# A change to a kernel

A Trainium2 kernel in Tile for eight cores. Each change is traced through the code before it is run; then its result is given, and at the end why.

## The inputs

From the reference program:

~~~python
kernel_name = 'mk_early_fusion_d1_tok_img768_r4_5a510f'
~~~

The reference program's inputs, by name, type and shape, before any split over the cores:

~~~text
x: bfloat16 [32, 3, 96, 96]
txt: bfloat16 [32, 77, 192]
L0_tok_offset_w: bfloat16 [512, 3, 16, 16]
L0_tok_offset_b: bfloat16 [512]
L0_tok_dconv_w: bfloat16 [192, 3, 16, 16]
L0_tok_bn_gamma: bfloat16 [192]
L0_tok_bn_beta: bfloat16 [192]
L0_attn_W_qkv: bfloat16 [192, 576]
L0_attn_b_qkv: bfloat16 [576]
L0_ffn_slots: bfloat16 [64, 192]
L0_ffn_scale: bfloat16 [64]
L0_ffn_fc1_weight: bfloat16 [64, 192, 768]
L0_ffn_fc1_bias: bfloat16 [64, 768]
L0_ffn_fc2_weight: bfloat16 [64, 768, 192]
L0_ffn_fc2_bias: bfloat16 [64, 192]
L0_ffn_norm_weight: bfloat16 [192]
~~~

## The kernel

This version passes the check below. Parts that the changes do not touch are left out, as marked.

~~~python
import numpy as np
import ml_dtypes
import concourse.bass as bass
from concourse import mybir
from concourse.libnrt import PhysicalAddress
from concourse.replica_groups import get_dma_mask_from_physical, logical_to_physical_core_id
BF = mybir.dt.bfloat16
F32 = mybir.dt.float32
I32 = mybir.dt.int32
ACT = mybir.ActivationFunctionType
ALU = mybir.AluOpType
AX = mybir.AxisListType
ENG = mybir.EngineType
GROUPS = [list(range(8))]
CORES = ("core_a", "core_b", "hbm")
NB = 4
R = 2
XP = 100
TXT = 77
WP = 96
IMG = 36
T = IMG + TXT
D = 192
D1 = D + 1
EPS = 1e-5
LOGEXP = "natural_log_exp_and_others"
GELU = "gelu_and_others"
def input_shard_spec():
    return {
        "x": (CORES, None, None, None),
        "txt": (CORES, None, None),
        "L0_ffn_fc1_weight": (CORES, None, None),
        "L0_ffn_fc1_bias": (CORES, None),
        "L0_ffn_fc2_weight": (CORES, None, None),
        "L0_ffn_fc2_bias": (CORES, None),
    }
C_ID, C_SEL, C_NSEL, C_MASK, C_PERM = 0, 128, 224, 320, 320 + T
C_END = C_PERM + T + 1
def _constants():
    real = np.array([(i % 6) * 6 + 2 * (i // 6 % 3) + i // 18 for i in range(IMG)] + list(range(IMG, T)))
    t, s = real[:, None], real[None, :]
    mask = np.where(s >= t, np.float32(0.99) ** np.maximum(s - t, 0).astype(np.float32), 0.0) / np.sqrt(np.float32(D))
    c = np.zeros((128, C_END), dtype=np.float32)
# ... lines 44 to 52 left out
def kernel(tc, ins, outs):
    nc = tc.nc
    V, S, P, G = nc.vector, nc.scalar, nc.tensor, nc.gpsimd
# ... lines 56 to 58 left out
    with tc.tile_pool(name="sb", bufs=1) as sb, \
            tc.tile_pool(name="wk", bufs=4) as wk, \
            tc.tile_pool(name="ps", bufs=1, space=bass.MemoryType.PSUM) as ps, \
            tc.tile_pool(name="hbm", bufs=1, space=bass.MemoryType.DRAM) as hbm, \
            tc.manual_schedule(engines={ENG.Activation, ENG.DVE, ENG.PE, ENG.SP, ENG.Pool}):
        def bank(n=512, dt=F32, parts=128, name="t"):
            return ps.tile([parts, n], dt, name=name, tag="t", bufs=3)
        def one(tag, n=512, parts=128):
            return ps.tile([parts, n], F32, name=tag, tag=tag)
        st = sb.tile([WP, 3, 768], BF, name="st")
# ... lines 69 to 71 left out
        zt = sb.tile([128, 512], BF, name="zt")
        V.memset(zt[:], 0.0)
        cst = sb.tile([128, C_END], BF, name="cst")
        ow = sb.tile([128, 4, 768], BF, name="ow")
        owd = [ins["L0_tok_offset_w"][i * 256:(i + 1) * 256].rearrange("(q o) c h w -> o q (c h w)", q=2) for i in range(2)]
        nc.sync.dma_start(out=ow[:, 0:2, :], in_=owd[0])
        nc.scalar.dma_start(out=cst[:, 0:C_NSEL], in_=consts_d[:, 0:C_NSEL])
        ident = cst[:, 0:128]
# ... lines 80 to 83 left out
        for b in range(NB):
            eng = (nc.sync, nc.scalar)[b % 2]
            p0 = b * 24
            xb = x[b].rearrange("c h w -> c (h w)")
# ... lines 88 to 91 left out
        G.dma_start(out=st[23:WP:24, :, 0:576], in_=xe[:, :, 90 * 96:96 * 96])
        nc.sync.dma_start(out=ow[:, 2:4, :], in_=owd[1])
        S.preload_act_table_set(LOGEXP)
        owT = sb.tile([97, 8, 512], BF, name="owT")
        nc.sync.dma_start(out=cst[:, C_NSEL:], in_=consts_d[:, C_NSEL:])
        nc.sync.dma_start(out=owT[96:97, 0, :], in_=ins["L0_tok_offset_b"].rearrange("(a n) -> a n", a=1))
        ofz = sb.tile([128, 4, 6, WP], BF, name="ofz")
        G.memset(ofz[:], 0.0)
        txs = sb.tile([TXT, NB, D], BF, name="txs")
        nc.sync.dma_start(out=txs[:], in_=txt.rearrange("b t d -> t b d"))
        dw = sb.tile([96, 2, 768], BF, name="dw")
        nc.sync.dma_start(out=dw[:], in_=ins["L0_tok_dconv_w"].rearrange("(h o) c y x -> o h (c y x)", h=2))
        wq = sb.tile([97, 2, 577], BF, name="wq")
        G.memset(wq[96:97, 1, :], 0.0)
        nc.sync.dma_start(out=wq[:96, :, 0:576], in_=ins["L0_attn_W_qkv"].rearrange("(h p) n -> p h n", h=2))
        nc.sync.dma_start(out=wq[96:97, 0, 0:576], in_=ins["L0_attn_b_qkv"].rearrange("(a n) -> a n", a=1))
        htok = sb.tile([T, NB, D1], BF, name="htok")
        gb = sb.tile([96, 2, 2], BF, name="gb")
        nc.sync.dma_start(out=gb[:, 0, :], in_=ins["L0_tok_bn_gamma"].rearrange("(h p) -> p h", h=2))
        nc.sync.dma_start(out=gb[:, 1, :], in_=ins["L0_tok_bn_beta"].rearrange("(h p) -> p h", h=2))
        nw = sb.tile([T, D], BF, name="nw")
        nc.sync.dma_start(out=nw[:], in_=ins["L0_ffn_norm_weight"].rearrange("(a n) -> a n", a=1).to_broadcast([T, D]))
        b2 = sb.tile([8, D], BF, name="b2")
        nc.sync.dma_start(out=b2[:], in_=ins["L0_ffn_fc2_bias"][:, :])
        w1 = sb.tile([97, 8, 2, 768], BF, name="w1")
        w2 = sb.tile([128, 8, 6, D], BF, name="w2")
        nc.sync.dma_start(out=w1[96:97, :, 0, :], in_=ins["L0_ffn_fc1_bias"].rearrange("(a s) n -> a s n", a=1))
        for s in range(8):
            nc.sync.dma_start(out=w1[:96, s], in_=ins["L0_ffn_fc1_weight"][s].rearrange("(h p) o -> p h o", h=2))
        for s in range(8):
            nc.sync.dma_start(out=w2[:, s], in_=ins["L0_ffn_fc2_weight"][s].rearrange("(j p) o -> p j o", j=6))
        epsv = sb.tile([128, 10], F32, name="epsv")
        eps_at = {}
        def const(val):
            if val not in eps_at:
                eps_at[val] = len(eps_at)
                V.memset(epsv[:, eps_at[val]:eps_at[val] + 1], val)
            return eps_at[val]
        SQ = float(np.sqrt(192.0))
        for val in (0.0, -1.0, EPS, EPS * EPS / (1 + EPS), D * EPS, float(np.log(SQ)), -float(np.log(SQ)), 1e-30):
            const(val)
        def rsqrt(dst, src, eps, np_, gain=1.0):
            i, g = const(eps), const(0.0 if gain == 1.0 else float(np.log(gain)))
            S.activation(dst, src, ACT.Ln, bias=epsv[:np_, i:i + 1])
            S.activation(dst, dst, ACT.Exp, scale=-0.5, bias=epsv[:np_, g:g + 1])
        def keep_warm(n, cols=512, tag="sacc0"):
            w = one(tag) if tag else bank()
            for _ in range(n):
                P.matmul(w[:, 0:cols], zt[:, 0:128], zt[:, 0:cols], start=True, stop=True, skip_group_check=True)
        ones = sb.tile([T, 128], BF, name="ones")
        V.memset(ones[:], 1.0)
        onef = sb.tile([128, 1], F32, name="onef")
        V.memset(onef[:], 1.0)
        XD = sb.tile([WP, 8, 3, XP], BF, name="XD")
        YD = sb.tile([WP, 7, 3, XP], BF, name="YD")
        XY = sb.tile([WP, 7, 3, XP], BF, name="XY")
        for t_ in (XD, YD):
            f = t_[:].rearrange("p r c w -> p (r c) w")
            V.memset(f[:, :, 0:R], 0.0)
            V.memset(f[:, :, R + 95:XP], 0.0)
        xT = sb.tile([97, 6, 2, 4, 24], BF, name="xT")
        G.memset(xT[96:97, :, 0, 0, :], 1.0)
        slots = sb.tile([64, D], BF, name="slots")
        G.dma_start(out=slots[:], in_=ins["L0_ffn_slots"][:, :])
        sscale = sb.tile([64, 1], BF, name="sscale")
        G.dma_start(out=sscale[:], in_=ins["L0_ffn_scale"].rearrange("(s a) -> s a", a=1))
        dwr = sb.tile([96, 2, 832], BF, name="dwr")
        V.memset(dwr[:, :, 0:64], 0.0)
        xh = sb.tile([97, 2, NB, T], BF, name="xh")
        V.memset(xh[96:97, 0], 1.0)
        yr = sb.tile([97, 8, 2, 8, NB], BF, name="yr")
        V.memset(yr[96:97, :, 0], 1.0)
        wT = sb.tile([128, 16, D], BF, name="wT")
        V.memset(wT[:, 8:16], 0.0)
        qT = sb.tile([96, 2, NB, T], BF, name="qT")
        kT = sb.tile([96, 2, NB, T], BF, name="kT")
        s1 = sb.tile([TXT, 2, NB], F32, name="s1")
        v1 = sb.tile([TXT, NB], F32, name="v1")
        g1 = sb.tile([TXT, NB], F32, name="g1")
        n1 = sb.tile([TXT, NB], F32, name="n1")
        junk = sb.tile([T, D], BF, name="junk")
        xt1 = sb.tile([TXT, NB, D], BF, name="xt1")
        ssq = sb.tile([64, 1], F32, name="ssq")
        sj = sb.tile([64, D], BF, name="sj")
        sl = sb.tile([64, D], BF, name="sl")
        slT = sb.tile([96, 2, 64], BF, name="slT")
        nm = sb.tile([TXT, NB], F32, name="nm")
        txc = sb.tile([TXT, NB, D1], BF, name="txc", tag="owr")
        wm = sb.tile([97, 2], F32, name="wm")
        b2T = sb.tile([128, 2, 8], BF, name="b2T")
        nws = sb.tile([T, D], BF, name="nws")
        def conv_weights():
            for h in range(2):
                G.tensor_copy(dwr[:, h, 64:].rearrange("o (y c x) -> o y c x", c=3, y=16),
                              dw[:, h].rearrange("o (c y x) -> o y c x", c=3, y=16))
            starts = [64 + q * 192 for q in range(4)] + [128 + q * 192 for q in range(4)] + [j * 192 for j in range(5)]
            pts = []
            for k0, k1 in ((0, 5), (5, 8), (8, 13)):
                pts.append(bank(1024, BF))
                for k in range(k0, k1):
                    n = min(128, 832 - starts[k])
                    for h in range(2):
                        o0 = (k - k0) * 192 + h * 96
                        P.transpose(pts[-1][:n, o0:o0 + 96], dwr[:, h, starts[k]:starts[k] + n], ident[:96, :96])
            return pts
        def conv_weights_out(pts):
            wTf = wT[:].rearrange("p k o -> p (k o)")
            S.copy(wTf[:, 0:960], pts[0][:, 0:960])
            S.copy(wTf[:, 960:1536], pts[1][:, 0:576])
            S.copy(wTf[0:64, 1536:2304], pts[2][0:64, 192:960])
            S.copy(wTf[64:128, 2304:3072], pts[2][64:128, 0:768])
        def text_stats(b):
            S.activation(junk[:TXT], txs[:, b], ACT.Square, accum_out=s1[:, 1, b:b + 1])
            S.activation(junk[:TXT], txs[:, b], ACT.Copy, accum_out=s1[:, 0, b:b + 1])
        def text_var():
            V.tensor_scalar(nm[:], s1[:, 0], -1.0 / D, None, op0=ALU.mult)
            V.tensor_mul(v1[:], nm[:], nm[:])
            V.scalar_tensor_tensor(v1[:], s1[:, 1], 1.0 / D, v1[:], op0=ALU.mult, op1=ALU.subtract)
            V.tensor_scalar(ssq[:], ssq[:], 1e-10, None, op0=ALU.max)
        def text_rstd():
            rsqrt(g1[:], v1[:], EPS, TXT)
            rsqrt(ssq[:], ssq[:], 0.0, 64)
        def text_bias():
            V.tensor_mul(n1[:], nm[:], g1[:])
            V.tensor_mul(ssq[:], ssq[:], sscale[:])
        def text_norm():
            for b in range(NB):
                S.activation(xt1[:, b], txs[:, b], ACT.Identity, scale=g1[:, b:b + 1], bias=n1[:, b:b + 1])
            S.activation(sl[:], slots[:], ACT.Copy, scale=ssq[:])
            S.mul(nws[:], nw[:], float((1.0 + EPS) ** -0.5))
        def text_centre():
            for b in range(NB):
                S.activation(txc[:, b, 0:D], txs[:, b], ACT.Identity, bias=nm[:, b:b + 1])
            S.mul(txc[:, :, D], nm[:], -1.0)
            nc.sync.dma_start(out=htok[IMG:T], in_=txc[:])
        def centre_v():
            wv = wq[:, :, 384:576]
            V.tensor_reduce(wm[:], wv, axis=AX.X, op=ALU.add)
            V.tensor_scalar(wm[:], wm[:], 1.0 / D, None, op0=ALU.mult)
            V.tensor_sub(wv, wv, wm[:].unsqueeze(2).to_broadcast([97, 2, D]))
            V.tensor_copy(wq[:, :, 576], wm[:])
        def text_transpose():
            pt = bank(1024, BF)
            for h in range(2):
                for b in range(NB):
                    o0 = (h * NB + b) * 78
                    P.transpose(pt[:96, o0:o0 + TXT], xt1[:, b, h * 96:(h + 1) * 96], ident[:TXT, :TXT])
            pu = bank(1024, BF)
            for h in range(2):
                P.transpose(pu[:96, h * 64:h * 64 + 64], sl[:, h * 96:(h + 1) * 96], ident[:64, :64])
            P.transpose(pu[:, 128:136], b2[:, 0:128], ident[:8, :8])
            P.transpose(pu[:, 136:144], b2[:, 64:192], ident[:8, :8])
            return pt, pu
        def text_out(pt, pu):
            S.copy(xh[:96, :, :, IMG:T], pt[:96, 0:8 * 78].rearrange("p (h b t) -> p h b t", h=2, b=NB)[:, :, :, 0:TXT])
            S.copy(slT[:].rearrange("p h s -> p (h s)"), pu[:96, 0:128])
            S.copy(b2T[:].rearrange("p i s -> p (i s)"), pu[:, 128:144])
        def text_qk(which):
            dst = (qT, kT)[which]
            pqs = []
            for h in range(2):
                pqs.append(one(("off0", "sacc2")[h], NB * TXT, 96) if which else bank(NB * TXT, parts=96))
                for c in range(2):
                    kk = 97 - c
                    o0 = which * D + h * 96
                    P.matmul(pqs[h][:], wq[:kk, c, o0:o0 + 96], xh[:kk, c, :, IMG:T], start=c == 0, stop=c == 1)
            def out_copy(copy):
                for h in range(2):
                    copy(dst[:, h, :, IMG:T], pqs[h][:].rearrange("p (b t) -> p b t", b=NB))
            return out_copy
        keep_warm(5, tag=None)
        owr = sb.tile([128, 4, 768], BF, name="owr", tag="owr")
        owp = {}
        def transpose_weights(o):
            V.tensor_copy(owr[:, o].rearrange("o (y c x) -> o y c x", c=3, y=16),
                          ow[:, o].rearrange("o (c y x) -> o y c x", c=3, y=16))
            owp[o] = bank(1024, BF) if o > 1 else ps.tile([128, 1024], BF, name="owp%d" % o, tag="off%d" % o)
            for k in range(8):
                P.transpose(owp[o][:96, k * 128:(k + 1) * 128], owr[:, o, k * 96:(k + 1) * 96], ident)
        def offset_weights(o):
            (V.tensor_copy if o % 2 else S.copy)(owT[:96, :, o * 128:(o + 1) * 128],
                                                 owp[o][:96, :].rearrange("p (k o) -> p k o", k=8))
        for o in range(2):
            transpose_weights(o)
        def spread(t4):
            return t4[:].rearrange("p w h (y c x) -> p (h y) c w x", y=2, c=3)
        def win(t, r0, c0):
            return t[:, r0:r0 + 4, :, c0:c0 + 96].rearrange("p y c (w x) -> p y c w x", w=6)
        xacc = [one("sacc%d" % i) for i in range(3)]
        def patches_out(pr):
            flat = pr[:].rearrange("p w h n -> p (w h n)")
            for i in range(12):
                n = min(128, 1152 - i * 96)
                o0 = (i % 4) * 96
                P.matmul(xacc[i // 4][:n, o0:o0 + 96], flat[:, i * 96:i * 96 + n], sel, start=True, stop=True,
                         skip_group_check=True)
        sacc = []
        def accumulate(pr, first, last, m, blocks=range(9)):
            flat = pr[:].rearrange("p w h n -> p (w h n)")
            for i in blocks:
                o0 = (i % 5) * 96
                P.matmul(sacc[i // 5][:, o0:o0 + 96], flat[:, i * 128:(i + 1) * 128], m,
                         start=first and i % 5 == 0, stop=last, skip_group_check=True)
        pr0 = sb.tile([WP, 6, 2, 96], BF, name="pr0")
# ... lines 296 to 302 left out
        patches_out(pr0)
        keep_warm(2, tag=None)
        for i in (1, 0, 2):
            (V.tensor_copy if i == 1 else S.copy)(
                xT[:96, 2 * i:2 * i + 2].rearrange("p a b c d -> p (a b c d)"), xacc[i][:96, 0:384])
        offp = []
        d = sb.tile([WP, 2, 384], BF, name="d")
        def offsets_out(qo, first=True, last=True):
            for wo in range(6):
                i = (qo * 6 + wo) * WP
                n = min(128, 24 * WP - i)
                P.matmul(offp[wo // 4][:n, (wo % 4) * 128:(wo % 4 + 1) * 128],
                         ofz[:].rearrange("p a w n -> p (a w n)")[:, i:i + n], ident,
                         start=first and qo == 0 and wo % 4 == 0, stop=last and qo == 3, skip_group_check=True)
        def offsets_in(qo):
            pt = bank(144)
            k = 0
            for q in range(4):
                for kh in range(2):
                    kk = 97 if k == 0 else 96
                    P.matmul(pt[:], owT[:kk, k, qo * 128:(qo + 1) * 128], xT[:kk, :, kh, q, :],
                             start=k == 0, stop=k == 7)
                    k += 1
            return (ofz[:, qo].rearrange("p w (b h q) -> p w h b q", b=4, h=6)[:, :, :, :, qo],
                    pt[:].rearrange("p (w h b) -> p w h b", w=6, h=6))
        taken = offsets_in(0)
        S.copy(*taken)
        transpose_weights(2)
        transpose_weights(3)
        V.tensor_sub(XD[:, :, :, R:R + 95].rearrange("p r c w -> p c r w"), stv[:, :, :, 1:96], stv[:, :, :, 0:95])
        V.tensor_copy(XD[:, :, :, R - 1:R].rearrange("p r c w -> p c r w"), stv[:, :, :, 0:1])
        V.tensor_scalar(XD[:, :, :, R + 95:R + 96].rearrange("p r c w -> p c r w"), stv[:, :, :, 95:96], -1.0, None, op0=ALU.mult)
        offset_weights(2)
        offset_weights(3)
        V.tensor_sub(XY[:, :, :, 0:XP - 1], XD[:, 1:8, :, 0:XP - 1], XD[:, 0:7, :, 0:XP - 1])
        centre_v()
        offp += [one("off0"), one("off1")]
        for qo in range(4):
            if qo < 3:
                taken = offsets_in(qo + 1)
            offsets_out(qo)
            if qo < 3:
                S.copy(*taken)
        sacc += [one("sacc0"), one("sacc1")]
        accumulate(pr0, True, False, sel)
        cw = conv_weights()
        keep_warm(2, tag="sacc2")
        text_stats(0)
        dv = d[:].rearrange("p y (k w j) -> p y k w j", k=4, w=6)
        for yx in range(2):
            S.copy(dv[:, yx, :, 0:4], offp[0][:WP, 0:512].rearrange("p (w k j y) -> p y k w j", w=4, k=4, j=16)[:, yx])
            V.tensor_copy(dv[:, yx, :, 4:6], offp[1][:WP, 0:256].rearrange("p (w k j y) -> p y k w j", w=2, k=4, j=16)[:, yx])
        rp = sb.tile([WP, 4, 2, 384], BF, name="rp")
        V.tensor_scalar(rp[:, 0], d[:], 0.0, 1.0, op0=ALU.max, op1=ALU.min)
        V.tensor_scalar(rp[:, 1], d[:], 0.0, -1.0, op0=ALU.min, op1=ALU.max)
        m1 = const(-1.0)
        S.activation(rp[:, 2], d[:], ACT.Relu, bias=epsv[:WP, m1:m1 + 1])
        S.activation(rp[:, 3], d[:], ACT.Relu, scale=-1.0, bias=epsv[:WP, m1:m1 + 1])
        far = sb.tile([WP, 2], F32, name="far")
        both = sb.tile([WP, 2, 384], BF, name="both")
        bjunk = sb.tile([WP, 2, 384], BF, name="bjunk")
        bprod = sb.tile([WP, 384], BF, name="bprod")
        def far_flags():
            S.activation(both[:], d[:], ACT.Abs)
            S.activation(both[:], both[:], ACT.Relu, bias=epsv[:WP, m1:m1 + 1])
            S.activation(bjunk[:], both[:], ACT.Relu, bias=epsv[:WP, m1:m1 + 1], accum_out=far[:, 1:2])
        def far_both():
            V.tensor_mul(bprod[:], both[:, 0], both[:, 1])
            S.activation(bjunk[:, 0], bprod[:], ACT.Copy, accum_out=far[:, 0:1])
        fs = sb.tile([1, 2], F32, name="fs")
        fi = sb.tile([1, 1], I32, name="fi")
        def far_sum():
            farp.append(bank(2, parts=1))
            P.matmul(farp[0][:], onef[:WP], far[:], start=True, stop=True)
        def far_level():
            V.tensor_scalar(fs[:], farp[0][:], 0.0, None, op0=ALU.is_gt)
            V.scalar_tensor_tensor(fi[:], fs[:, 1:2], 2.0, fs[:, 0:1], op0=ALU.mult, op1=ALU.add)
        farp, levels = [], []
        def load_level():
            levels.append(nc.values_load(fi[0:1, 0:1], min_val=0, max_val=3))
        def text_rest():
            for b in (1, 2, 3):
                text_stats(b)
            S.activation(sj[:], slots[:], ACT.Square, accum_out=ssq[:])
        gaps = {0: far_flags, 1: text_rest, 3: far_both, 4: lambda: conv_weights_out(cw),
                7: lambda: (text_var(), text_rstd()), 10: far_sum, 11: far_level, 12: lambda: (text_bias(), text_norm(), load_level())}
        shift = [0, -1, 1, -2]
        wgt = sb.tile([WP, 4, 4, 384], BF, name="wgt")
        def cross(i, j):
            return win(XY, R + shift[i], R + shift[j]), wgt[:, i, j, :], (i == 3) != (j == 3)
        def weights(i, j0, j1):
            V.tensor_mul(wgt[:, i, j0:j1], rp[:, j0:j1, 1, :], rp[:, i, 0, :].unsqueeze(1).to_broadcast([WP, j1 - j0, 384]))
        def spread_weights(w):
            return w.rearrange("p (k w x) -> p k w x", k=4, w=6).unsqueeze(2).to_broadcast([WP, 4, 3, 6, 16])
        def product(eng, term, name, half=None):
            img, w, neg = term
            pr = wk.tile([WP, 6, 2, 96], BF, name=name, bufs=2 if eng is G else 4)
            wb = spread_weights(w)
            if half is None:
                eng.tensor_mul(spread(pr), img, wb)
            else:
                eng.tensor_mul(spread(pr)[:, 0:2], img[:, 0:2], wb[:, 0:2])
                half.tensor_mul(spread(pr)[:, 2:4], img[:, 2:4], wb[:, 2:4])
            return pr, nsel if neg else sel
        xs_ = [(win(XD, R, R + shift[j]), rp[:, j, 1, :], j == 3) for j in range(4)]
        ys_ = [(win(YD, R + shift[j], R), rp[:, j, 0, :], j == 3) for j in range(4)]
        on_pool = [(None, ys_[1]), (None, ys_[2]), (None, ys_[3]), (1, cross(1, 2)), (1, cross(1, 3)), (2, cross(2, 1))]
        have = {None}
        on_vec = [xs_[0], xs_[1], ys_[0], (0, 0, 4), cross(0, 0), cross(0, 1), (1, 0, 4), xs_[2], xs_[3], cross(0, 2), cross(0, 3),
                  (2, 0, 2), cross(1, 0), cross(1, 1), (3, 0, 2), cross(2, 0), cross(3, 0), cross(3, 1)]
        tv, tp, n = 0.0, 0.0, 0
        pooled = []
        def feed_pool(count):
            nonlocal tp
            for _ in range(count):
                tp += 2.45
                pooled.append((tp, product(G, on_pool.pop(0)[1], "prp")))
        def drain_pool(now):
            while pooled and pooled[0][0] <= now:
                pr, m = pooled.pop(0)[1]
                accumulate(pr, False, False, m)
        feed_pool(2)
        for item in on_vec:
            if len(item) == 3 and isinstance(item[0], int):
                weights(*item)
                have.add(item[0])
                tv += 0.9
                continue
# ... lines 431 to 443 left out
        def far_samples():
            fb = sb.tile([WP, 6144], F32, name="fb", tag="og")
# ... lines 446 to 457 left out
            for yx in range(2):
                V.tensor_copy(d3[:, yx, :, 0:4], offp[0][:WP, 0:512].rearrange("p (w k j y) -> p y k w j", w=4, k=4, j=16)[:, yx])
                V.tensor_copy(d3[:, yx, :, 4:6], offp[1][:WP, 0:256].rearrange("p (w k j y) -> p y k w j", w=2, k=4, j=16)[:, yx])
            V.tensor_scalar(d32, d32, 97.0, -97.0, op0=ALU.min, op1=ALU.max)
            top = sb.tile([WP, 1], F32, name="top")
            topb = sb.tile([WP, 1], BF, name="topb")
            V.tensor_reduce(top[:], d32.rearrange("p y n -> p (y n)"), axis=AX.X, op=ALU.max, apply_absolute_value=True)
            V.tensor_copy(topb[:], top[:])
            pt = bank(WP, parts=1)
            P.matmul(pt[:], topb[:], ident[:WP, :WP], start=True, stop=True)
            mf = sb.tile([1, 1], F32, name="mf")
            mi = sb.tile([1, 1], I32, name="mi")
            mb_ = sb.tile([1, 1], BF, name="mb_")
            ms = sb.tile([WP, 1], F32, name="ms")
            V.tensor_reduce(mf[:], pt[:], axis=AX.X, op=ALU.max)
            V.tensor_scalar(mf[:], mf[:], 2.5, 97.0, op0=ALU.add, op1=ALU.min)
            V.tensor_copy(mi[:], mf[:])
# ... lines 475 to 479 left out
            FP, PW = 97, 290
            FN = 112640
            xpad = hbm.tile([12, FN], BF, name="xpad")
            xi = xpad[:, FP * PW:FP * PW + 96 * PW].rearrange("c (h w) -> c h w", w=PW)[:, :, FP:FP + 96]
            wide = xpad[:].rearrange("c n -> (c n)").rearrange("(p n) -> p n", p=128)
            for n0 in range(0, 10560, 512):
                n1_ = min(10560, n0 + 512)
                nc.sync.dma_start(out=wide[:, n0:n1_], in_=zt[:, 0:n1_ - n0])
            nc.sync.dma_start(out=xi, in_=x.rearrange("b c h w -> (b c) h w"))
            wn = wgt[:].rearrange("p i j n -> p (i j n)")
            V.memset(wn, 0.0)
            V.memset(acc, 0.0)
            V.tensor_scalar(cur[:, 0], d32[:, 0], ms[:], None, op0=ALU.add)
            span = reach * 2 + 1
            with tc.For_i(0, span, 1) as i:
                V.scalar_tensor_tensor(hat[:, 0], cur[:, 0], -1.0, cur[:, 0], op0=ALU.mult, op1=ALU.max)
                V.tensor_scalar(hat[:, 0], hat[:, 0], -1.0, 1.0, op0=ALU.mult, op1=ALU.add)
                V.tensor_scalar(cur[:, 0], cur[:, 0], -1.0, None, op0=ALU.add)
                V.tensor_scalar(cur[:, 1], d32[:, 1], ms[:], None, op0=ALU.add)
                with tc.For_i(0, span, 1) as j:
                    at = (i + FP - reach) * PW + (j + FP - reach)
                    for b in range(NB):
                        nc.sync.dma_start(
                            out=wn[b * 24:b * 24 + 24, 0:3480].rearrange("p (c f) -> p c f", c=3),
                            in_=xpad[b * 3:b * 3 + 3, bass.ds(at, 96 * PW)].rearrange("c (p f) -> p c f", p=24))
                    V.scalar_tensor_tensor(hat[:, 1], cur[:, 1], -1.0, cur[:, 1], op0=ALU.mult, op1=ALU.max)
                    V.tensor_scalar(hat[:, 1], hat[:, 1], -1.0, 1.0, op0=ALU.mult, op1=ALU.add)
                    V.tensor_scalar(cur[:, 1], cur[:, 1], -1.0, None, op0=ALU.add)
                    V.tensor_scalar(hat[:, 1], hat[:, 1], 0.0, None, op0=ALU.max)
                    V.scalar_tensor_tensor(hat[:, 1], hat[:, 0], 0.0, hat[:, 1], op0=ALU.max, op1=ALU.mult)
                    V.tensor_mul(tmp.rearrange("p w h (y c x) -> p (h y) c w x", y=2, c=3),
                                 wn[:, 0:3480].rearrange("p (c r w) -> p r c w", c=3, r=4)[:, :, :, 0:96].rearrange(
                                     "p r c (w x) -> p r c w x", w=6),
                                 hat[:, 1].rearrange("p (k w x) -> p k w x", k=4, w=6).unsqueeze(2).to_broadcast([WP, 4, 3, 6, 16]))
                    V.tensor_add(acc, acc, tmp)
            pr = wk.tile([WP, 6, 2, 96], BF, name="pr")
            V.tensor_copy(pr[:], acc)
            accumulate(pr, True, True, sel)
        level = levels[0]
        with tc.If(level > 0, preferred_fallthrough_block=True) as corners:
            for i in (2, 3):
                weights(i, 2, 4)
            late, m = product(G, cross(2, 2), "prp", V)
            for i, j in ((2, 3), (3, 2)):
                pr, mj = product(V, cross(i, j), "pr")
                accumulate(pr, False, False, mj)
            pr = wk.tile([WP, 6, 2, 96], BF, name="pr")
            img, w, neg = cross(3, 3)
            assert not neg
            wb = spread_weights(w)
            accumulate(late, False, False, m)
            for w0, w1_ in ((0, 4), (4, 6)):
                V.tensor_mul(spread(pr)[:, :, :, w0:w1_], img[:, :, :, w0:w1_], wb[:, :, :, w0:w1_])
                accumulate(pr, False, True, sel, range(w0 * 3 // 2, w1_ * 3 // 2))
        with corners.Else():
            keep_warm(6, tag="sacc2")
        with tc.If(level > 1, preferred_fallthrough_block=False):
            far_samples()
        sT = sb.tile([128, 9, 96], BF, name="sT")
        S.copy(sT[:, 0:5].rearrange("p i n -> p (i n)"), sacc[0][:, 0:480])
        V.tensor_copy(sT[:, 5:9].rearrange("p i n -> p (i n)"), sacc[1][:, 0:384])
        text_centre()
        keep_warm(1, tag="sacc2")
        yp = [one("off1", 144), one("sacc1", 144)]
        wTf = wT[:].rearrange("p k o -> p (k o)")
        for h in range(2):
            for par in range(2):
                for q in range(4):
                    for k, blk in ((4 * par + q, 2 * par), (8 + 4 * par + q, 1)):
                        o0 = k * D + h * 96
                        n = 96 if h else 128
                        P.matmul(yp[h][:n, par * 72:par * 72 + 72], wTf[:, o0:o0 + n], sT[:, blk:9:3, q * 24:(q + 1) * 24],
                                 start=q == 0 and blk != 1, stop=q == 3 and blk == 1)
        yp = [y[:96] for y in yp]
        bst = sb.tile([96, 12], F32, name="bst")
        bsr = sb.tile([96, 8, 12], F32, name="bsr")
        for h in range(2):
            V.bn_stats(bst[:, h * 6:(h + 1) * 6], yp[h])
        text_out_q = text_qk(0)
        text_out_k = text_qk(1)
        text_out_q(S.copy)
        S.preload_act_table_set(GELU)
        text_out_k(S.copy)
        keep_warm(8, tag="sacc0")
        halves = sb.tile([96, 2], F32, name="halves")
        V.memset(halves[:], -0.5)
        with tc.collective(replica_groups=GROUPS, shared_outs=[bsr[:]], sems=1) as cc:
            inc = cc.remote_dma_broadcast_einops(bsr[:], bst[:], remote_sem=cc.sems[0], repeat="R p f -> S p R f")
            cc.wait_inc(cc.sems[0], inc, acquire=[bsr[:]])
        T1 = T + 1
        U = T1 // 2
        og = sb.tile([U, 8, NB, 2 * D], BF, name="og", tag="og")
        mv = sb.tile([96, 2, 2], F32, name="mv")
        for h in range(2):
            V.bn_aggr(mv[:, h], bsr[:, :, h * 6:(h + 1) * 6])
        bsc = sb.tile([96, 2], F32, name="bsc")
        bbi = sb.tile([96, 2], F32, name="bbi")
        mg = sb.tile([96, 2], F32, name="mg")
        V.tensor_scalar(bsc[:], mv[:, :, 1], EPS, None, op0=ALU.add)
        G.tensor_tensor(bsc[:], bsc[:], halves[:], op=ALU.pow)
        G.memset(og[:, 0:2], 0.0)
        V.scalar_tensor_tensor(mg[:], mv[:, :, 0], -1.0, gb[:, 0, :], op0=ALU.mult, op1=ALU.mult)
        V.tensor_mul(bbi[:], mg[:], bsc[:])
        V.tensor_add(bbi[:], bbi[:], gb[:, 1, :])
        V.tensor_mul(bsc[:], bsc[:], gb[:, 0, :])
        hT = sb.tile([96, 2, NB, IMG], BF, name="hT")
        for h in range(2):
            S.activation(hT[:, h].rearrange("p b i -> p i b"), yp[h].rearrange("p (i b) -> p i b", b=NB),
                         ACT.Gelu, bias=bbi[:, h:h + 1], scale=bsc[:, h:h + 1])
        S.preload_act_table_set(LOGEXP)
        NI = NB * IMG
# ... lines 591 to 594 left out
        xc = sb.tile([97, 2, NI], BF, name="xc")
        sq = sb.tile([96, 2, NI], BF, name="sq")
        for h in range(2):
            V.scalar_tensor_tensor(xc[:96, h], sm[:], -1.0 / D, hT[:, h].rearrange("p b t -> p (b t)"), op0=ALU.mult, op1=ALU.add)
        V.tensor_mul(sq[:], xc[:96], xc[:96])
        pqk = [one(t_, 2 * NI, 96) for t_ in ("off0", "sacc2")]
        def image_qk(which, c):
            kk = 97 - c
            for h in range(2):
                o0 = which * D + h * 96
                P.matmul(pqk[which][:, h * NI:(h + 1) * NI], wq[:kk, c, o0:o0 + 96], xc[:kk, c],
                         start=h == 0 and c == 1, stop=c == 0, skip_group_check=True)
# ... lines 607 to 609 left out
        for which in range(2):
            image_qk(which, 1)
        pm = bank(NB, parts=IMG)
        for b in range(NB):
            for h in range(2):
                P.matmul(pm[:, b:b + 1], hT[:, h, b, :], ones[:96, 0:1], start=h == 0, stop=h == 1)
        pt = bank(1024, BF)
        for b in range(NB):
            for h in range(2):
                P.transpose(pt[:IMG, b * D + h * 96:b * D + h * 96 + 96], xc[:96, h, b * IMG:(b + 1) * IMG], ident[:96, :96])
        rs = sb.tile([128, NI], F32, name="rs")
        ie, ig, im = const(D * EPS), const(float(np.log(SQ))), const(-float(np.log(SQ)))
        S.activation(rs[:], vr[:], ACT.Ln, bias=epsv[:, ie:ie + 1])
        S.activation(xc[96:97, 0], rs[96:97], ACT.Exp, scale=0.5, bias=epsv[96:97, im:im + 1])
        S.activation(rs[:96], rs[:96], ACT.Exp, scale=-0.5, bias=epsv[:96, ig:ig + 1])
        for which in range(2):
            image_qk(which, 0)
        rsb = rs[:96].rearrange("p (b t) -> p b t", b=NB)
        for which, dst in ((0, qT), (1, kT)):
            V.tensor_mul(dst[:, :, :, 0:IMG], pqk[which][:].rearrange("p (h b t) -> p h b t", h=2, b=NB),
                         rsb.unsqueeze(1).to_broadcast([96, 2, NB, IMG]))
        for h in range(2):
            G.tensor_mul(xh[:96, h, :, 0:IMG], xc[:96, h].rearrange("p (b t) -> p b t", b=NB), rsb)
        G.memset(og[:, 2:8], 0.0)
        S.copy(htok[0:IMG, :, 0:D], pt[:IMG, 0:NB * D].rearrange("p (b d) -> p b d", b=NB))
        S.mul(htok[0:IMG, :, D], pm[:], 1.0 / D)
        pairs = ((0, 1), (2, 3))
        v = sb.tile([T, NB, D1], BF, name="v")
        pp = sb.tile([T, NB, T], BF, name="pp")
        keep_warm(2, tag="sacc1")
        scps, pvs = [], []
        def values(pr2):
            pvs.append(one("sacc%d" % pr2, 2 * D1, T))
            for i, b in enumerate(pairs[pr2]):
                for c in range(2):
                    kk = 97 - c
                    P.matmul(pvs[pr2][:, i * D1:(i + 1) * D1], xh[:kk, c, b, :], wq[:kk, c, 384:577], start=c == 0, stop=c == 1)
            S.copy(v[:, 2 * pr2:2 * pr2 + 2].rearrange("p b d -> p (b d)"), pvs[pr2][:])
        values(0)
# ... lines 649 to 657 left out
        for pr2, bs in enumerate(pairs):
            for i, b in enumerate(bs):
                o = h2p[pr2][:, i * D1:(i + 1) * D1]
                P.matmul(o, ident[:T, :T], htok[:, b, :], start=True, stop=False)
                P.matmul(o, pp[:, b, :], v[:, b, :], start=False, stop=True)
        keep_warm(8, tag="sacc1")
        h2 = sb.tile([T, NB, D], BF, name="h2")
        hm = sb.tile([T, NB], F32, name="hm")
        vs = sb.tile([T, 2 * NB], F32, name="vs")
        un = sb.tile([T, NB, D], BF, name="un")
        xn = sb.tile([T, NB, D], BF, name="xn")
        ju = sb.tile([T, D], BF, name="ju")
        nrm = sb.tile([T, NB], F32, name="nrm")
        dgt = sb.tile([T, NB, T], BF, name="dgt")
        tokT = sb.tile([96, 2, NB, T], BF, name="tokT")
        def hc(pr2):
            return h2p[pr2][:, 0:2 * D1].rearrange("p (b d) -> p b d", b=2)
        def var_sum(b):
            S.activation(junk[:], hc(b // 2)[:, b % 2, 0:D], ACT.Square, accum_out=vs[:, b:b + 1])
        for pr2, bs in enumerate(pairs):
            V.tensor_mul(un[:, bs[0]:bs[0] + 2], hc(pr2)[:, :, 0:D], nws[:].unsqueeze(1).to_broadcast([T, 2, D]))
        for b in (2, 3, 1):
            V.scalar_tensor_tensor(ju[:], un[:, b], 1.0, un[:, b], op0=ALU.mult, op1=ALU.mult,
                                   accum_out=vs[:, NB + b:NB + b + 1])
        var_sum(0)
        S.activation(junk[:], un[:, 0], ACT.Square, accum_out=vs[:, NB:NB + 1])
        for b in (1, 2, 3):
            var_sum(b)
        i0, i1 = const(EPS * EPS / (1 + EPS)), const(1e-30)
        S.activation(vs[:, NB:], vs[:, NB:], ACT.Ln, bias=epsv[:T, i1:i1 + 1])
        S.activation(vs[:, 0:NB], vs[:, 0:NB], ACT.Ln, scale=1.0 / D, bias=epsv[:T, i0:i0 + 1])
        S.activation(vs[:], vs[:], ACT.Exp, scale=-0.5)
        V.scalar_tensor_tensor(nrm[:], vs[:, 0:NB], 1e5, vs[:, NB:], op0=ALU.mult, op1=ALU.min)
        tkp = []
        for b in range(NB):
            if b % 2:
                S.activation(dgt[:, b], ident[:T, :T], ACT.Copy, scale=nrm[:, b:b + 1])
            else:
                V.tensor_scalar(dgt[:, b], ident[:T, :T], nrm[:, b:b + 1], None, op0=ALU.mult)
        for pr2, bs in enumerate(pairs):
            tkp.append(bank(4 * T, parts=96))
# ... lines 699 to 707 left out
        dm = sb.tile([64, NB], F32, name="dm")
        dg = sb.tile([64, NB, 64], BF, name="dg")
        for pr2, bs in enumerate(pairs):
            bb = slice(bs[0], bs[0] + 2)
            for c in range(2):
                P.matmul(lst[pr2][:], slT[:, c, :], tokT[:, c, bb, :], start=c == 0, stop=c == 1)
            V.tensor_reduce(dm[:, bb], lst[pr2][:].rearrange("p (b t) -> p b t", b=2), axis=AX.X, op=ALU.max, negate=True)
        for b in range(NB):
            for c in range(2):
# ... lines 717 to 726 left out
        for b in range(NB):
            V.tensor_scalar(xn[:, b], un[:, b], vs[:, b:b + 1], None, op0=ALU.mult)
        for b in range(NB):
            for c in range(2):
                P.matmul(lts[1][:, b * 64:(b + 1) * 64], tokT[:, c, b, :], slT[:, c, :], start=c == 0, stop=c == 1)
        de = sb.tile([T, NB, 64], BF, name="de")
# ... lines 733 to 740 left out
        dsr = sb.tile([96, 256], F32, name="dsr")
        S.activation(dsr[:], dsp[:], ACT.Ln)
        S.activation(dsr[:], dsr[:], ACT.Exp, scale=-1.0)
        keep_warm(5, tag="sacc0")
        cm = sb.tile([T, NB], F32, name="cm")
        V.tensor_reduce(cm[:], lts[1][:].rearrange("p (b s) -> p b s", b=NB), axis=AX.X, op=ALU.max, negate=True)
        ys = sb.tile([96, 8, 2, 8, NB], BF, name="ys")
        for h in range(2):
# ... lines 749 to 756 left out
        ce = sb.tile([T, NB, 64], BF, name="ce")
        cs = sb.tile([T, NB], F32, name="cs")
        cn = sb.tile([T, NB, 64], BF, name="cn")
        for b in range(NB):
            S.activation(ce[:, b], lts[1][:, b * 64:(b + 1) * 64], ACT.Exp, bias=cm[:, b:b + 1], accum_out=cs[:, b:b + 1])
        S.preload_act_table_set(GELU)
        V.reciprocal(cs[:], cs[:])
        V.tensor_mul(cn[:], ce[:], cs[:].unsqueeze(2).to_broadcast([T, NB, 64]))
        cT = sb.tile([64, NB, T1], BF, name="cT")
# ... lines 766 to 773 left out
        hg = sb.tile([128, 8, 6, 32], BF, name="hg", tag="owr")
# ... lines 775 to 786 left out
        y2s = [sb.tile([128, 8, 8, NB], BF, name="y2s%d" % i) for i in range(2)]
        y2r = [sb.tile([128, 8, 8, NB], BF, name="y2r%d" % i) for i in range(2)]
        y2c = sb.tile([64, NB, D], BF, name="y2c")
        def combine(b, d0, d1):
            for k in range(2):
                P.matmul(fos[b][:, k * D + d0:k * D + d1], cT[:, b, k:T1:2], y2c[:, b, d0:d1], start=False, stop=k == 1 and d1 == D,
                         skip_group_check=True)
# ... lines 794 to 821 left out
        ot = sb.tile([U, NB, 2, D], BF, name="ot")
        def to_root(arm, r):
            base = arm.logical - arm.logical % 8
            root = logical_to_physical_core_id(base, arm.node_id_4)
            return root, get_dma_mask_from_physical(logical_to_physical_core_id(base + r, arm.node_id_4), root)
# ... lines 827 to 843 left out
        for b in range(NB):
            eng = (nc.sync, nc.scalar)[b % 2]
            eng.dma_start(out=bass.AP(tensor=ow_, offset=b * T * D, ap=[[2 * D, U - 1], [1, 2 * D]]),
                          in_=ot[0:U - 1, b].rearrange("p k d -> p (k d)"))
        nc.sync.dma_start(out=out[0:NB, T - 1:T, :].rearrange("b t d -> t b d"), in_=ot[U - 1:U, :, 0, :])
        for b in range(NB):
            src = bass.AP(tensor=ow_, offset=(NB + b) * T * D, ap=[[2 * D, U - 1], [NB * T * D, 7], [1, 2 * D]])
            (nc.sync, nc.scalar)[b % 2].dma_start(out=src, in_=og[0:U - 1, 1:8, b, :])
        nc.sync.dma_start(out=out[NB:, T - 1:T, :].rearrange("b t d -> t b d"),
                          in_=og[U - 1:U, 1:8, :, 0:D].rearrange("p r b d -> p (r b) d"))
~~~

## The check

Each version is built for the chip and then run in the instruction-level simulator with its race detector on. The run must end, and the outputs must be finite and agree with the reference within bounds. A version can fail by a data race, a semaphore race, a deadlock, NaN or inf, wrong values, a read of memory that it has not written, or a refusal by the build. The simulator fills memory that was never written with NaN and refuses most reads of bytes that still belong to an earlier tile. Tile gives a tile its slot at its first write; tiles of one tag take their slots in the order in which the code first writes them, while other ready work may be reordered; a deadlock over slots is found when the kernel is built.

## Change 1, to the kernel above

~~~diff
--- before.py
+++ after.py
@@ -166,9 +166,7 @@
         qT = sb.tile([96, 2, NB, T], BF, name="qT")
         kT = sb.tile([96, 2, NB, T], BF, name="kT")
         s1 = sb.tile([TXT, 2, NB], F32, name="s1")
-        v1 = sb.tile([TXT, NB], F32, name="v1")
         g1 = sb.tile([TXT, NB], F32, name="g1")
-        n1 = sb.tile([TXT, NB], F32, name="n1")
         junk = sb.tile([T, D], BF, name="junk")
         xt1 = sb.tile([TXT, NB, D], BF, name="xt1")
         ssq = sb.tile([64, 1], F32, name="ssq")
@@ -176,7 +174,7 @@
         sl = sb.tile([64, D], BF, name="sl")
         slT = sb.tile([96, 2, 64], BF, name="slT")
         nm = sb.tile([TXT, NB], F32, name="nm")
-        txc = sb.tile([TXT, NB, D1], BF, name="txc", tag="owr")
+        txc = sb.tile([TXT, NB, D1], BF, name="txc")
         wm = sb.tile([97, 2], F32, name="wm")
         b2T = sb.tile([128, 2, 8], BF, name="b2T")
         nws = sb.tile([T, D], BF, name="nws")
@@ -200,30 +198,24 @@
             S.copy(wTf[:, 960:1536], pts[1][:, 0:576])
             S.copy(wTf[0:64, 1536:2304], pts[2][0:64, 192:960])
             S.copy(wTf[64:128, 2304:3072], pts[2][64:128, 0:768])
-        def text_stats(b):
-            S.activation(junk[:TXT], txs[:, b], ACT.Square, accum_out=s1[:, 1, b:b + 1])
+        def text_sum(b):
             S.activation(junk[:TXT], txs[:, b], ACT.Copy, accum_out=s1[:, 0, b:b + 1])
-        def text_var():
-            V.tensor_scalar(nm[:], s1[:, 0], -1.0 / D, None, op0=ALU.mult)
-            V.tensor_mul(v1[:], nm[:], nm[:])
-            V.scalar_tensor_tensor(v1[:], s1[:, 1], 1.0 / D, v1[:], op0=ALU.mult, op1=ALU.subtract)
-            V.tensor_scalar(ssq[:], ssq[:], 1e-10, None, op0=ALU.max)
+        def text_centre():
+            S.mul(nm[:], s1[:, 0], -1.0 / D)
+            for b in range(NB):
+                S.activation(txc[:, b, 0:D], txs[:, b], ACT.Identity, bias=nm[:, b:b + 1])
+            for b in range(NB):
+                S.activation(junk[:TXT], txc[:, b, 0:D], ACT.Square, accum_out=s1[:, 1, b:b + 1])
+            S.mul(txc[:, :, D], nm[:], -1.0)
+            nc.sync.dma_start(out=htok[IMG:T], in_=txc[:])
         def text_rstd():
-            rsqrt(g1[:], v1[:], EPS, TXT)
+            rsqrt(g1[:], s1[:, 1], D * EPS, TXT, SQ)
             rsqrt(ssq[:], ssq[:], 0.0, 64)
-        def text_bias():
-            V.tensor_mul(n1[:], nm[:], g1[:])
-            V.tensor_mul(ssq[:], ssq[:], sscale[:])
         def text_norm():
             for b in range(NB):
-                S.activation(xt1[:, b], txs[:, b], ACT.Identity, scale=g1[:, b:b + 1], bias=n1[:, b:b + 1])
+                S.mul(xt1[:, b], txc[:, b, 0:D], g1[:, b:b + 1])
             S.activation(sl[:], slots[:], ACT.Copy, scale=ssq[:])
             S.mul(nws[:], nw[:], float((1.0 + EPS) ** -0.5))
-        def text_centre():
-            for b in range(NB):
-                S.activation(txc[:, b, 0:D], txs[:, b], ACT.Identity, bias=nm[:, b:b + 1])
-            S.mul(txc[:, :, D], nm[:], -1.0)
-            nc.sync.dma_start(out=htok[IMG:T], in_=txc[:])
         def centre_v():
             wv = wq[:, :, 384:576]
             V.tensor_reduce(wm[:], wv, axis=AX.X, op=ALU.add)
@@ -347,7 +339,7 @@
         accumulate(pr0, True, False, sel)
         cw = conv_weights()
         keep_warm(2, tag="sacc2")
-        text_stats(0)
+        text_sum(0)
         dv = d[:].rearrange("p y (k w j) -> p y k w j", k=4, w=6)
         for yx in range(2):
             S.copy(dv[:, yx, :, 0:4], offp[0][:WP, 0:512].rearrange("p (w k j y) -> p y k w j", w=4, k=4, j=16)[:, yx])
@@ -382,10 +374,16 @@
             levels.append(nc.values_load(fi[0:1, 0:1], min_val=0, max_val=3))
         def text_rest():
             for b in (1, 2, 3):
-                text_stats(b)
+                text_sum(b)
             S.activation(sj[:], slots[:], ACT.Square, accum_out=ssq[:])
+            text_centre()
+        def slots_floor():
+            V.tensor_scalar(ssq[:], ssq[:], 1e-10, None, op0=ALU.max)
+        def slots_scale():
+            V.tensor_mul(ssq[:], ssq[:], sscale[:])
         gaps = {0: far_flags, 1: text_rest, 3: far_both, 4: lambda: conv_weights_out(cw),
-                7: lambda: (text_var(), text_rstd()), 10: far_sum, 11: far_level, 12: lambda: (text_bias(), text_norm(), load_level())}
+                7: lambda: (slots_floor(), text_rstd()), 10: far_sum, 11: far_level,
+                12: load_level, 13: lambda: (slots_scale(), text_norm())}
         shift = [0, -1, 1, -2]
         wgt = sb.tile([WP, 4, 4, 384], BF, name="wgt")
         def cross(i, j):
@@ -538,7 +536,6 @@
         sT = sb.tile([128, 9, 96], BF, name="sT")
         S.copy(sT[:, 0:5].rearrange("p i n -> p (i n)"), sacc[0][:, 0:480])
         V.tensor_copy(sT[:, 5:9].rearrange("p i n -> p (i n)"), sacc[1][:, 0:384])
-        text_centre()
         keep_warm(1, tag="sacc2")
         yp = [one("off1", 144), one("sacc1", 144)]
         wTf = wT[:].rearrange("p k o -> p (k o)")
~~~

### Trace

1. Hunks in order.
 - Hunk 1: tiles `v1` and `n1` go.
 - Hunk 2: `txc` ([77, 4, 193] bf16) loses `tag="owr"` and takes a tag of its own.
 - Hunk 3: `text_sum`, a new `text_centre` (with `nm` on ScalarE and the squares of `txc`), `text_rstd` with a gain, `text_norm` from `txc`.
 - Hunk 4: `text_sum(0)`.
 - Hunk 5: `text_rest` calls `text_centre`; `slots_floor` and `slots_scale` are new; gap 12 becomes `load_level`, gap 13 is new.
 - Hunk 6: the late `text_centre()` goes.

2. Arithmetic. `s1[:, 1]` now holds the sum of (x − mean)², which is D·var. `rsqrt(g1[:], s1[:, 1], D * EPS, TXT, SQ)` gives exp(−0.5·ln(D·var + D·EPS) + ln √D), or 1/√(var + EPS). Both constants, `D * EPS` and `float(np.log(SQ))`, are in the preset list, so `epsv` (10 columns) does not grow. The values match, apart from one bf16 rounding of `txc`.

3. Order of the text data. Gap 1 runs `text_sum` for b = 1, 2, 3, after `text_sum(0)`, so all four columns of `s1[:, 0]` are written before `S.mul(nm[:], s1[:, 0], -1.0 / D)`. `nm` is then the bias of four activations on the same engine. The Trainium skill's Vector engine page warns that a same-engine read-after-write through a scalar operand needs a wait; these are Tile tiles with tracked accesses, so the dependency gets its semaphore. `txc[:, b, 0:D]` is written before its squares are taken, and column D before the DMA to `htok`.

4. Does `ssq` keep its order? ScalarE accumulates it in gap 1. `slots_floor` on VectorE and then `text_rstd` on ScalarE follow in gap 7, `slots_scale` in gap 13, and `text_norm` reads it last. The chain is tracked and acyclic.

5. Is gap 13 reached? `on_vec` has 18 items, of which `(0, 0, 4)`, `(1, 0, 4)`, `(2, 0, 2)` and `(3, 0, 2)` are weights. That leaves 14 products, indices 0 to 13 if the lookup precedes the increment; key 0 being in use suits that. The loop tail (431 to 443) is left out, as is the call of `text_transpose`; no fault can be read from them.

6. SP queue. The `htok[IMG:T]` DMA waits for ScalarE's gap 1, which waits on no later SP work. `load_level` follows `far_level`, and `text_norm` comes after the load. No cycle is visible. `S.mul(xt1[:, b], txc[:, b, 0:D], g1[:, b:b + 1])` has a [77, 1] fp32 scale, which ScalarE's scale operand takes; whether this wrapper takes it is not shown.

7. Tag `owr`. Before, it held `owr`, `txc`, `hg` in turn in one slot of max 6144 bytes. Now it holds `owr` and `hg` (8·6·32·2 = 3072), still 6144. So `txc` adds its whole size: 4·193·2 = 1544, padded to 1568 bytes per partition. `v1` and `n1` give back 32 each. Net growth is 1504 bytes. Is there room?

8. SBUF sum of the version before, bytes per partition, each padded to 32, part one.
 - `st` 4608, `zt` 1024, `cst` (547 columns) 1120, `ow` 6144, `owT` 8192, `ofz` 4608: 25696.
 - `txs` 1536, `dw` 3072, `wq` 2336, `htok` 1568, `gb` 32, `nw` 384, `b2` 384: 35008.
 - `w1` 24576, `w2` 18432, `epsv` 64, `ones` 256, `onef` 32: 78368.
 - `XD` 4800, `YD` 4224, `XY` 4224, `xT` 2304, `slots` 384, `sscale` 32, `dwr` 3328: 97664.
 - `xh` 1824, `yr` 1024, `wT` 6144, `qT` and `kT` 3648, four small stats 128: 110432.
 - `junk` 384, `xt1` 1536, `ssq` 32, `sj` and `sl` 768, `slT` 256, `nm`, `wm`, `b2T` 96, `nws` 384, `owr` 6144: 120032.

9. Part two.
 - `pr0` 2304, `d` 1536, `rp` 6144, `far` 32, `both` and `bjunk` 3072, `bprod` 768, `fs` and `fi` 64, `wgt` 12288: 146240.
 - `pr` four slots and `prp` two, 2304 each, 13824: 160064. Tag `og` (`fb` 6144·4, `og` 12288·2) 24576: 184640.
 - Six small far tiles 192, `sT` 1728, `bst` 64, `bsr` 384, `halves`, `mv`, `bsc`, `bbi`, `mg` 160: 187168.
 - `hT`, `xc`, `sq`, `rs` 576 each: 189472. `v` 1568, `pp` 928, `h2` 1536, `hm`, `vs` 64, `un`, `xn` 3072, `ju` 384, `nrm` 32: 197056.
 - `dgt` 928, `tokT` 1824, `dm` 32, `dg` 512, `de` 512, `dsr` 1024, `cm` 32, `ys` 1024: 202944.
 - `ce`, `cn`, `cs` 1056, `cT` 928, `y2s` and `y2r` 2048, `y2c` 1536, `ot` 3072: 211584.

10. The limit. The Trainium skill's SBUF page gives 224 KiB active per partition less 16 KiB of descriptor scratch, about 208 KiB = 212992 bytes. The printed tiles of the passing version leave 1408 bytes, less whatever tiles stand in the omitted lines. Adding 1504 gives 213088, which is 96 over on printed tiles alone. Any SBUF tile in the omitted lines with a tag of its own raises that. If padding were finer the printed total would drop by several hundred bytes, so the margin on printed tiles is thin; the omitted stretches (softmax sums, output staging) probably hold some small tiles too.

11. Could slots of finished tiles be reused across tags? `sb` is one pool with `bufs=1`, open for the whole kernel, and without `offset=` its slots are shared only by tag. The code itself shares `owr` among `owr`, `txc`, `hg` and `og` with `fb`, which is what a full pool calls for. Nothing printed frees room for a separate `txc`.

12. Weighing. The data flow, arithmetic and ordering of the moved text work close on printed lines. The one fault found is space: giving `txc` its own tag costs 1504 net bytes where at most 1408 remain. That would be met at build, before any run. The forecast is a refusal for lack of SBUF; the remaining doubt is the exact usable size and padding.

Verdict before the run: the build refuses it (chance of passing: 15 in 100).

### Result

The version was refused by the build.

~~~text
ValueError: Not enough space for pool "wk" with 13.5 kb per partition, max_allocated=0 in MemoryType.SB. There was 13.25 kb per partition left
Pool allocated at kernel.py:73
~~~

## Trying a fix

Steps 7 to 10 found it. Pool `wk` is the 13824 bytes of step 9, 13.5 kb; 13.25 kb is what remains, 256 bytes short, from the net 1504 that change 1 adds. That tag supplies the room: in gap 1 `owr` is already consumed.

~~~diff
--- before.py
+++ after.py
@@ -175,5 +175,5 @@
         slT = sb.tile([96, 2, 64], BF, name="slT")
         nm = sb.tile([TXT, NB], F32, name="nm")
-        txc = sb.tile([TXT, NB, D1], BF, name="txc")
+        txc = sb.tile([TXT, NB, D1], BF, name="txc", tag="owr")
         wm = sb.tile([97, 2], F32, name="wm")
         b2T = sb.tile([128, 2, 8], BF, name="b2T")
~~~

The shared slot returns 1568 bytes, so `wk` fits with about 1312 to spare. First writes stay in the order `owr`, `txc`, `hg`: the weight transposes precede gap 1, and `text_norm` and the `htok` DMA precede `hg`, so no slot cycle appears. The remaining risk is a second fault hidden by the refusal: whether the left-out loop tail reaches gap 13 before the text transposes. Fourteen products make that likely. Chance of passing: 83 in 100.

The patched version passed the check.

The pass confirms the space cure: the slot shared again with `owr` and `hg` makes the pools fit. The forecast's reading of the left-out loop tail was a guess; the pass shows no fault there, and the patched version was not run on a chip. It gives up only the separate `txc` slot, so tag order returns. Writing the slot squares to `junk` instead of `sj` would free 384 bytes if no left-out line uses `sj`, untested.

## Why change 1 failed

In a `bufs=1` pool, where no tile passes a `bufs=` or an `offset=` of its own, tiles of one tag cost one slot, sized to the largest; a tile with its own tag adds its whole padded size. Pools share one partition, so growth of `sb` can appear as a shortage in another pool. Before the change, `txc` stood in the slot that `owr` had already sized, so it cost nothing.

On a chip. The build refuses this version, so no program exists and nothing reaches a chip.

The trace in hindsight. Steps 7 to 10 decided the case and hold. Step 10's 1408 bytes were for printed tiles only, as it says: the message, which counts every tile, puts the overrun at about 256 bytes, so about 1250 were really left. The difference of roughly 160 bytes lies in the usable size, about 212,800 rather than 212992; the omitted lines hold no further SBUF tiles. The refusal agrees with the padding assumed, without printing it. Step 11's "Nothing printed frees room" is too strong: `sj` is only scratch in the printed lines, and `junk` could stand in for its 384 bytes. Step 5 rested partly on left-out loop lines, and the patched version keeps gap 13. It also keeps the scale operand of step 6, which the check accepted.

To carry over. When a change drops a shared `tag` from a tile while SBUF is nearly full, add the tile's whole padded size once per slot, subtract the tiles removed and whatever the old slot shrinks by if the tile was its largest, and compare with the bytes left after every pool, since a later pool may be the one refused.
